# A change to a kernel

A Trainium2 kernel in Tile for eight cores. Each change is traced through the code before it is run; then its result is given, and at the end why.

## The inputs

From the reference program:

~~~python
kernel_name = 'mk_xattn_ffn_d1_seqx_r8_9951dc'
~~~

The reference program's inputs, by name, type and shape, before any split over the cores:

~~~text
x: bfloat16 [32, 64, 128]
ctx_1024: bfloat16 [32, 64, 128]
L0_xattn_w_q: bfloat16 [128, 128]
L0_xattn_w_k: bfloat16 [128, 128]
L0_xattn_w_v: bfloat16 [128, 128]
L0_ffn_shared_w1: bfloat16 [512, 128]
L0_ffn_shared_w2: bfloat16 [128, 512]
L0_ffn_experts_w1: bfloat16 [8, 512, 128]
L0_ffn_experts_w2: bfloat16 [8, 128, 512]
L0_ffn_gate_w: bfloat16 [8, 128]
~~~

## The kernel

This version passes the check below.

~~~python
import concourse.bass as bass
from concourse import mybir
from concourse.libnrt import CoreAddress, get_dma_mask_from_physical, logical_to_physical_core_id
BF = mybir.dt.bfloat16
F32 = mybir.dt.float32
U32 = mybir.dt.uint32
ALU = mybir.AluOpType
ACT = mybir.ActivationFunctionType
AX = mybir.AxisListType
ENG = mybir.EngineType
def input_shard_spec():
    eight = ("core_a", "core_b", "hbm")
    return {"x": (eight, None, None), "ctx_1024": (eight, None, None)}
def kernel(tc, ins, outs):
    nc = tc.nc
    P, D, T, E, H, HT = 128, 128, 2, 8, 512, 4
    out = outs[0]
    x_d = ins["x"][:, :, :].rearrange("b s d -> (b s) d").rearrange("(t p) d -> p t d", p=P)
    c_d = ins["ctx_1024"][:, :, :].rearrange("b s d -> (b s) d").rearrange("(t p) d -> p t d", p=P)
    with tc.sbuf_pool(name="sb", bufs=1) as sb, tc.sbuf_pool(name="work", bufs=3) as wk, \
            tc.manual_schedule(engines={ENG.PE, ENG.Activation, ENG.DVE, ENG.Pool, ENG.SP}):
        def t_(shape, dt, name):
            return sb.tile(shape, dt, name=name)
        fps_cm = tc.psum_pool(name="fps", bufs=1)
        fps = fps_cm.__enter__()
        def front(name, shape, dt=F32):
            return fps.tile(shape, dt, name=name, tag="f", bufs=7)
        X = t_([P, T, D], BF, "X")
        cT = t_([P, 1, T * P], BF, "cT")
        wq = t_([P, D], BF, "wq")
        wkk = t_([P, D], BF, "wkk")
        wv = t_([P, D], BF, "wv")
        gw = t_([E, D], BF, "gw")
        w1s = t_([P, 1, H], BF, "w1s")
        w2s = t_([P, HT, D], BF, "w2s")
        w1d = ins["L0_ffn_experts_w1"][:, :, :].rearrange("e h d -> (e h) d")
        w2d = ins["L0_ffn_experts_w2"][:, :, :].rearrange("e d h -> (e d) h")
        G = 4
        w1T = [t_([P, 1, G * H], BF, f"w1T{g}") for g in range(E // G)]
        w2T = [t_([P, HT, G * D], BF, f"w2T{g}") for g in range(E // G)]
        ident = t_([P, P], BF, "ident")
        cen = t_([P, P], BF, "cen")
        mask = t_([P, P], BF, "mask")
        iota = t_([P, E], F32, "iota")
        eps1 = t_([P, 1], F32, "eps1")
        junk = t_([P, 256], BF, "junk")
        NEG = -1e30
        nc.sync.dma_start(out=X[:], in_=x_d)
        nc.sync.dma_start(out=wq[:], in_=ins["L0_xattn_w_q"][:, :])
        nc.sync.dma_start_transpose(out=cT[:], in_=ins["ctx_1024"][:, :, :].rearrange("b s d -> (b s) d"))
        nc.gpsimd.dma_start(out=wkk[:], in_=ins["L0_xattn_w_k"][:, :])
        nc.scalar.preload_act_table_set("natural_log_exp_and_others")
        nc.sync.dma_start_transpose(out=w1s[:], in_=ins["L0_ffn_shared_w1"][:, :])
        nc.sync.dma_start_transpose(out=w1T[0][:], in_=w1d[0:G * H, :])
        nc.sync.dma_start_transpose(out=w2s[:], in_=ins["L0_ffn_shared_w2"][:, :])
        nc.sync.dma_start_transpose(out=w2T[0][:], in_=w2d[0:G * D, :])
        nc.sync.dma_start_transpose(out=w1T[1][:], in_=w1d[G * H:2 * G * H, :])
        nc.sync.dma_start_transpose(out=w2T[1][:], in_=w2d[G * D:2 * G * D, :])
        nc.vector.memset(junk[:], 0.0)
        nc.vector.memset(ident[:], 0.0)
        nc.vector.memset(eps1[:], 1e-5 * D)
        nc.vector.memset(mask[:], 0.0)
        nc.gpsimd.affine_select(out=ident[:], in_=ident[:], compare_op=ALU.not_equal, fill=1.0, base=0, pattern=[[-1, P]], channel_multiplier=1)
        nc.gpsimd.dma_start(out=wv[:], in_=ins["L0_xattn_w_v"][:, :])
        nc.gpsimd.affine_select(out=mask[:], in_=mask[:], compare_op=ALU.is_ge, fill=NEG, base=0, pattern=[[-1, P]], channel_multiplier=1)
        nc.gpsimd.memset(mask[64:128, 0:64], NEG)
        nc.gpsimd.dma_start(out=gw[:], in_=ins["L0_ffn_gate_w"][:, :])
        nc.gpsimd.iota(iota[:], pattern=[[1, E]], base=0, channel_multiplier=0, allow_small_or_imprecise_dtypes=True)
        nc.vector.tensor_scalar_add(cen[:], ident[:], -1.0 / D)
        xtp = front("xtp", [P, T, P], BF)
        dum = fps.tile([P, 512], F32, name="dum", tag="d", bufs=1)
        def spin(n, w=P):
            for _ in range(n):
                nc.tensor.matmul(dum[:, 0:w], lhsT=junk[:, 0:P], rhs=junk[:, 0:w], start=True, stop=True)
        def stats(st, mv, src):
            nc.vector.bn_stats(out=st, in_=src)
            nc.vector.bn_aggr(out=mv, in_=st)
        st1 = t_([P, T, 6], F32, "st1")
        mv1 = t_([P, T, 2], F32, "mv1")
        rs = t_([P, T], F32, "rs")
        lnv = t_([P, T], F32, "lnv")
        wqc = t_([P, P], BF, "wqc")
        xT = t_([P, T, P], BF, "xT")
        qT = t_([P, T, P], BF, "qT")
        kT = t_([P, T, P], BF, "kT")
        V = t_([P, T, P], BF, "V")
        spin(6, 256)
        wqcp = front("wqcp", [P, P])
        ktp = [front(f"ktp{t}", [P, P]) for t in range(T)]
        qtp = [front(f"qtp{t}", [P, P]) for t in range(T)]
        S0 = front("S0", [P, P])
        for t in range(T):
            nc.tensor.transpose(xtp[:, t, :], X[:, t, :], ident[:])
        nc.tensor.matmul(wqcp[:], lhsT=cen[:], rhs=wq[:], start=True, stop=True)
        nc.tensor.matmul(S0[:], lhsT=ident[:], rhs=mask[:], start=True, stop=False)
        for t in range(T):
            nc.vector.bn_stats(out=st1[:, t, :], in_=X[:, t, :])
        nc.vector.tensor_copy(xT[:, 0, :], xtp[:, 0, :])
        for t in range(T):
            nc.vector.bn_aggr(out=mv1[:, t, :], in_=st1[:, t, :])
        nc.scalar.copy(wqc[:], wqcp[:])
        nc.scalar.copy(xT[:, 1, :], xtp[:, 1, :])
        nc.scalar.activation(lnv[:], mv1[:, :, 1], ACT.Ln, bias=eps1[:], scale=float(D))
        S1 = front("S1", [P, P])
        S = [S0, S1]
        vp = front("vp", [P, T, P])
        nc.tensor.matmul(ktp[0][:], lhsT=wkk[:], rhs=cT[:, 0, 0:P], start=True, stop=True)
        nc.tensor.matmul(qtp[0][:], lhsT=wqc[:], rhs=xT[:, 0, :], start=True, stop=True)
        nc.tensor.matmul(ktp[1][:], lhsT=wkk[:], rhs=cT[:, 0, P:2 * P], start=True, stop=True)
        nc.tensor.matmul(qtp[1][:], lhsT=wqc[:], rhs=xT[:, 1, :], start=True, stop=True)
        for t in range(T):
            nc.vector.tensor_copy(kT[:, t, :], ktp[t][:])
            nc.scalar.copy(qT[:, t, :], qtp[t][:])
            if t == 0:
                nc.scalar.activation(rs[:], lnv[:], ACT.Exp, scale=-0.5)
        nrs = t_([P, T], F32, "nrs")
        nc.vector.tensor_scalar_mul(nrs[:], rs[:], -1.0)
        nc.tensor.matmul(S0[:], lhsT=qT[:, 0, :], rhs=kT[:, 0, :], start=False, stop=True)
        nc.tensor.matmul(S1[:], lhsT=ident[:], rhs=mask[:], start=True, stop=False)
        nc.tensor.matmul(S1[:], lhsT=qT[:, 1, :], rhs=kT[:, 1, :], start=False, stop=True)
        for t in range(T):
            nc.tensor.matmul(vp[:, t, :], lhsT=cT[:, 0, t * P:(t + 1) * P], rhs=wv[:], start=True, stop=True)
        spin(5)
        nmr = t_([P, T], F32, "nmr")
        pr = t_([P, T, P], BF, "pr")
        sm = t_([P, T], F32, "sm")
        low = t_([P, P], F32, "low")
        for t in range(T):
            nc.vector.tensor_scalar(low[:], S[t][:], nrs[:, t:t + 1], 3e38, ALU.mult, ALU.min, accum_out=nmr[:, t:t + 1])
        nc.scalar.activation(pr[:, 0, :], S[0][:], ACT.Exp, bias=nmr[:, 0:1], scale=rs[:, 0:1], accum_out=sm[:, 0:1])
        nc.scalar.copy(V[:], vp[:])
        nc.scalar.activation(pr[:, 1, :], S[1][:], ACT.Exp, bias=nmr[:, 1:2], scale=rs[:, 1:2], accum_out=sm[:, 1:2])
        ri = t_([P, T], F32, "ri")
        smb = t_([P, 1], BF, "smb")
        e2 = t_([P, 1], F32, "e2")
        dg = t_([P, P], BF, "dg")
        pT = t_([P, T, P], BF, "pT")
        x2 = t_([P, T, P], F32, "x2")
        st2 = t_([P, T, 6], F32, "st2")
        mv2 = t_([P, T, 2], F32, "mv2")
        r2 = t_([P, T], F32, "r2")
        xn = t_([P, T, P], BF, "xn")
        xnT = t_([P, T, P], BF, "xnT")
        ptp = [front(f"ptp{t}", [P, P], BF) for t in range(T)]
        op1 = front("op1", [P, P])
        gwp = front("gwp", [P, E], BF)
        z0 = front("z0", [P, P])
        gT = t_([P, E], BF, "gT")
        nc.tensor.transpose(ptp[0][:], pr[:, 0, :], ident[:])
        nc.vector.tensor_scalar_mul(dg[:], ident[:], sm[:, 0:1])
        nc.vector.tensor_copy(pT[:, 0, :], ptp[0][:])
        nc.tensor.transpose(gwp[:], gw[:], ident[0:E, 0:E])
        nc.scalar.copy(gT[:], gwp[:])
        spin(1)
        nc.tensor.matmul(z0[:], lhsT=dg[:], rhs=X[:, 0, :], start=True, stop=False)
        spin(1)
        nc.tensor.matmul(z0[:], lhsT=pT[:, 0, :], rhs=V[:, 0, :], start=False, stop=True)
        nc.tensor.transpose(ptp[1][:], pr[:, 1, :], ident[:])
        nc.scalar.copy(pT[:, 1, :], ptp[1][:])
        nc.vector.tensor_copy(smb[:], sm[:, 0:1])
        nc.vector.tensor_scalar(e2[:], smb[:], smb[:], 1e-5, ALU.mult, ALU.mult)
        nc.vector.reciprocal(ri[:, 0:1], smb[:])
        spin(5)
        nc.tensor.matmul(op1[:], lhsT=pT[:, 1, :], rhs=V[:, 1, :], start=True, stop=True)
        spin(7)
        fps_cm.__exit__(None, None, None)
        stats(st2[:, 0, :], mv2[:, 0, :], z0[:])
        nc.vector.reciprocal(ri[:, 1:2], sm[:, 1:2])
        nc.vector.tensor_scalar_mul(x2[:, 0, :], z0[:], ri[:, 0:1])
        nc.vector.scalar_tensor_tensor(x2[:, 1, :], op1[:], ri[:, 1:2], X[:, 1, :], ALU.mult, ALU.add)
        mhalf = t_([P, 1], F32, "mhalf")
        ve = t_([P, 1], F32, "ve")
        euler = t_([P, 1], F32, "euler")
        nc.gpsimd.memset(mhalf[:], -0.5)
        nc.gpsimd.memset(euler[:], 2.718281828459045)
        nc.scalar.activation(lnv[:, 0:1], mv2[:, 0, 1:2], ACT.Ln, bias=e2[:])
        nc.scalar.activation(r2[:, 0:1], lnv[:, 0:1], ACT.Exp, scale=-0.5)
        nc.scalar.preload_act_table_set("silu_and_others")
        nc.vector.tensor_scalar(xn[:, 0, :], z0[:], mv2[:, 0, 0:1], r2[:, 0:1], ALU.subtract, ALU.mult)
        nc.vector.bn_stats(out=st2[:, 1, :], in_=x2[:, 1, :])
        nc.vector.bn_aggr(out=mv2[:, 1, :], in_=st2[:, 1, :])
        nc.vector.tensor_scalar_add(ve[:], mv2[:, 1, 1:2], 1e-5)
        nc.gpsimd.tensor_tensor(r2[:, 1:2], ve[:], mhalf[:], op=ALU.pow)
        every = [[t_([P // 2, 4, 2, D], BF, f"every{t}{g}") for g in range(2)] for t in range(T)]
        with tc.psum_pool(name="ps", bufs=1) as ps:
            def big(name, shape, dt=F32):
                return ps.tile(shape, dt, name=name, tag="h", bufs=3)
            def small(name, shape, dt=F32):
                return ps.tile(shape, dt, name=name, tag="a", bufs=2)
            xnp0 = small("xnp0", [P, P], BF)
            nc.tensor.transpose(xnp0[:], xn[:, 0, :], ident[:])
            h_of = {i: big(f"h{i}", [P, 2, HT, P]) for i in range(2)}
            for k in range(HT):
                nc.tensor.matmul(h_of[1][:, 1, k, :], lhsT=junk[:, 0:P], rhs=junk[:, 0:P], start=True, stop=True)
            nc.vector.tensor_copy(xnT[:, 0, :], xnp0[:])
            nc.vector.tensor_scalar(xn[:, 1, :], x2[:, 1, :], mv2[:, 1, 0:1], r2[:, 1:2], ALU.subtract, ALU.mult)
            lgp = [None, None]
            def logits(t):
                lgp[t] = small(f"lgp{t}", [P, E])
                nc.tensor.matmul(lgp[t][:], lhsT=xnT[:, t, :], rhs=gT[:], start=True, stop=True)
            m8 = t_([P, T, 8], F32, "m8")
            i8 = t_([P, T, 8], U32, "i8")
            idf = t_([P, T, 2], F32, "idf")
            df = t_([P, T], F32, "df")
            ex = t_([P, T], F32, "ex")
            ex1 = t_([P, T], F32, "ex1")
            ga = t_([P, T, 2, E], F32, "ga")
            gs = t_([P, T, E], F32, "gs")
            gates = t_([P, T, E], F32, "gates")
            lg = t_([P, T, E], F32, "lg")
            def route_lg(t):
                nc.vector.tensor_copy(lg[:, t, :], lgp[t][:])
            def route_a(t):
                nc.vector.tensor_tensor(df[:, t:t + 1], m8[:, t, 1:2], m8[:, t, 0:1], op=ALU.subtract)
                nc.vector.max_index(i8[:, t, :], m8[:, t, :], lg[:, t, :])
            def route_exp(t):
                nc.gpsimd.tensor_tensor(ex[:, t:t + 1], euler[:], df[:, t:t + 1], op=ALU.pow)
            def route_hot(t):
                eng = nc.vector if t == 0 else nc.gpsimd
                eng.tensor_copy(idf[:, t, :], i8[:, t, 0:2])
                for k in range(2):
                    eng.tensor_scalar(ga[:, t, k, :], iota[:], idf[:, t, k:k + 1], None, ALU.is_equal)
            def route_b(t):
                nc.vector.tensor_scalar_add(ex1[:, t:t + 1], ex[:, t:t + 1], 1.0)
                nc.vector.scalar_tensor_tensor(gs[:, t, :], ga[:, t, 1, :], ex[:, t:t + 1], ga[:, t, 0, :], ALU.mult, ALU.add)
                nc.vector.reciprocal(ex1[:, t:t + 1], ex1[:, t:t + 1])
                nc.vector.tensor_scalar_mul(gates[:, t, :], gs[:, t, :], ex1[:, t:t + 1])
            groups = [[(0, -1)], [(0, 0), (0, 1)], [(0, 2), (0, 3)], [(1, -1), (1, 0)], [(1, 1), (1, 2)],
                      [(1, 3)], [(0, 4), (0, 5)], [(0, 6), (0, 7)], [(1, 4), (1, 5)], [(1, 6)], [(1, 7)]]
            acc = t_([P, T, D], F32, "acc")
            y = [t_([P, D], BF, f"y{t}") for t in range(T)]
            s_of, o_of = {}, {}
            n = len(groups)
            def up(i, only=None):
                if i not in h_of:
                    h_of[i] = big(f"h{i}", [P, 2, HT, P])
                h = h_of[i]
                for j, (t, e) in enumerate(groups[i]):
                    if only is not None and j != only:
                        continue
                    for k in range(HT):
                        if e < 0:
                            w = w1s[:, 0, k * P:(k + 1) * P]
                        else:
                            o = (e % G) * H + k * P
                            w = w1T[e // G][:, 0, o:o + P]
                        nc.tensor.matmul(h[:, j, k, :], lhsT=w, rhs=xnT[:, t, :], start=True, stop=True)
            def silu(i):
                m = len(groups[i])
                s = wk.tile([P, 2, HT, P], BF, name=f"s{i}", tag="s")
                nc.scalar.activation(s[:, 0:m], h_of[i][:, 0:m], ACT.Silu)
                s_of[i] = s
            def down(i):
                m = len(groups[i])
                if i == n - 3:
                    o = [small(f"o{i}a", [P, D])[:], big(f"o{i}b", [P, D])[:]]
                elif i == n - 1:
                    o = [big(f"o{i}", [P, D])[:]]
                else:
                    ot = small(f"o{i}", [P, 2, D])
                    o = [ot[:, j, :] for j in range(m)]
                for j, (t, e) in enumerate(groups[i]):
                    for k in range(HT):
                        if e < 0:
                            w = w2s[:, k, :]
                        else:
                            w = w2T[e // G][:, k, (e % G) * D:(e % G + 1) * D]
                        nc.tensor.matmul(o[j], lhsT=s_of[i][:, j, k, :], rhs=w, start=(k == 0), stop=(k == HT - 1))
                o_of[i] = o
            def fold(i, only=None):
                for j, (t, e) in enumerate(groups[i]):
                    if only is not None and j != only:
                        continue
                    o = o_of[i][j]
                    a = acc[:, t, :]
                    if e < 0:
                        nc.vector.tensor_add(a, o, x2[:, t, :])
                    else:
                        nc.vector.scalar_tensor_tensor(y[t][:] if e == E - 1 else a, o, gates[:, t, e:e + 1], a, ALU.mult, ALU.add)
            xnp1 = small("xnp1", [P, P], BF)
            seen = t_([P, 1], F32, "seen")
            up(0)
            silu(0)
            up(1)
            silu(1)
            logits(0)
            route_lg(0)
            up(2, 0)
            nc.tensor.transpose(xnp1[:], xn[:, 1, :], ident[:])
            up(2, 1)
            nc.vector.max(m8[:, 0, :], lg[:, 0, :])
            nc.vector.tensor_copy(xnT[:, 1, :], xnp1[:])
            route_a(0)
            route_exp(0)
            silu(2)
            down(0)
            logits(1)
            route_lg(1)
            route_hot(0)
            fold(0)
            route_b(0)
            for i in range(n):
                if i > 0:
                    down(i)
                if i + 3 < n:
                    up(i + 3)
                    silu(i + 3)
                if i == 3:
                    route_b(1)
                if i == n - 1:
                    nc.vector.tensor_copy(seen[:], o_of[i][0][:, 0:1])
                if i == 1:
                    nc.vector.max(m8[:, 1, :], lg[:, 1, :])
                    fold(i, 0)
                    route_a(1)
                    route_exp(1)
                    route_hot(1)
                    fold(i, 1)
                elif i > 1:
                    fold(i)
            out_v = out[:, :, :].rearrange("b s d -> (b s) d").rearrange("(g r t a b) d -> t g a r (b d)", g=2, r=4, t=T, b=2)
            with tc.collective(replica_groups=[list(range(8))], shared_outs=[e[:] for es in every for e in es], sems=2 * T) as cc:
                for arm in tc.SwitchCoreId([ENG.Pool, ENG.SP], n=128):
                    me = arm.logical % 8
                    here = int(arm) % 128
                    def core(r):
                        return logical_to_physical_core_id(arm.logical - me + r, arm.node_id_4)
                    to = CoreAddress.from_physical(core(0))
                    engines = get_dma_mask_from_physical(here, core(0))
                    g = me // 4
                    for t in range(T):
                        sem = cc.sems[2 * t + g].sem
                        pieces = [([y[t][p:p + 1, :]], [bass.Dst(every[t][g][p // 2:p // 2 + 1, me % 4, p % 2, :], rid=to.rid, pnc=to.pnc, write_sem=sem)]) for p in range(P)]
                        cc.remote_dma_fused([bass.RemoteDMATransfer(dma_engine_mask=engines, pieces=pieces)])
                    if me == 0:
                        for t in range(T):
                            for g in range(2):
                                n_in = sum(get_dma_mask_from_physical(core(4 * g + r), here).bit_count() for r in range(4))
                                cc.wait_inc(cc.sems[2 * t + g], n_in, acquire=[every[t][g][:]])
                                eng = nc.gpsimd if g == 1 else nc.sync
                                eng.dma_start(out=out_v[t, g], in_=every[t][g][:].rearrange("a r b d -> a r (b d)"))
~~~

## The check

Each version is built for the chip and then run in the instruction-level simulator with its race detector on. The run must end, and the outputs must be finite and agree with the reference within bounds. A version can fail by a data race, a semaphore race, a deadlock, NaN or inf, wrong values, a read of memory that it has not written, or a refusal by the build. The simulator fills memory that was never written with NaN and refuses most reads of bytes that still belong to an earlier tile. Tile gives a tile its slot at its first write; tiles of one tag take their slots in the order in which the code first writes them, while other ready work may be reordered; a deadlock over slots is found when the kernel is built.

## Change 1, to the kernel above

~~~diff
--- before.py
+++ after.py
@@ -215,18 +215,19 @@
                 nc.vector.max_index(i8[:, t, :], m8[:, t, :], lg[:, t, :])
             def route_exp(t):
                 nc.gpsimd.tensor_tensor(ex[:, t:t + 1], euler[:], df[:, t:t + 1], op=ALU.pow)
+                nc.gpsimd.tensor_scalar_add(ex1[:, t:t + 1], ex[:, t:t + 1], 1.0)
             def route_hot(t):
                 eng = nc.vector if t == 0 else nc.gpsimd
                 eng.tensor_copy(idf[:, t, :], i8[:, t, 0:2])
                 for k in range(2):
                     eng.tensor_scalar(ga[:, t, k, :], iota[:], idf[:, t, k:k + 1], None, ALU.is_equal)
             def route_b(t):
-                nc.vector.tensor_scalar_add(ex1[:, t:t + 1], ex[:, t:t + 1], 1.0)
+                nc.vector.reciprocal(ex1[:, t:t + 1], ex1[:, t:t + 1])
                 nc.vector.scalar_tensor_tensor(gs[:, t, :], ga[:, t, 1, :], ex[:, t:t + 1], ga[:, t, 0, :], ALU.mult, ALU.add)
-                nc.vector.reciprocal(ex1[:, t:t + 1], ex1[:, t:t + 1])
+            def route_c(t):
                 nc.vector.tensor_scalar_mul(gates[:, t, :], gs[:, t, :], ex1[:, t:t + 1])
-            groups = [[(0, -1)], [(0, 0), (0, 1)], [(0, 2), (0, 3)], [(1, -1), (1, 0)], [(1, 1), (1, 2)],
-                      [(1, 3)], [(0, 4), (0, 5)], [(0, 6), (0, 7)], [(1, 4), (1, 5)], [(1, 6)], [(1, 7)]]
+            groups = [[(0, -1)], [(0, 0), (0, 1)], [(0, 2), (1, -1)], [(0, 3), (1, 0)], [(1, 1), (1, 2)], [(1, 3)],
+                      [(0, 4), (1, 4)], [(0, 5), (0, 6)], [(0, 7), (1, 5)], [(1, 6)], [(1, 7)]]
             acc = t_([P, T, D], F32, "acc")
             y = [t_([P, D], BF, f"y{t}") for t in range(T)]
             s_of, o_of = {}, {}
@@ -254,7 +255,7 @@
                 m = len(groups[i])
                 if i == n - 3:
                     o = [small(f"o{i}a", [P, D])[:], big(f"o{i}b", [P, D])[:]]
-                elif i == n - 1:
+                elif i > n - 3:
                     o = [big(f"o{i}", [P, D])[:]]
                 else:
                     ot = small(f"o{i}", [P, 2, D])
@@ -297,26 +298,27 @@
             logits(1)
             route_lg(1)
             route_hot(0)
+            nc.vector.max(m8[:, 1, :], lg[:, 1, :])
+            route_b(0)
+            route_a(1)
             fold(0)
-            route_b(0)
+            route_c(0)
+            route_exp(1)
+            route_hot(1)
             for i in range(n):
                 if i > 0:
                     down(i)
                 if i + 3 < n:
                     up(i + 3)
                     silu(i + 3)
-                if i == 3:
-                    route_b(1)
                 if i == n - 1:
                     nc.vector.tensor_copy(seen[:], o_of[i][0][:, 0:1])
-                if i == 1:
-                    nc.vector.max(m8[:, 1, :], lg[:, 1, :])
+                if i == 2:
                     fold(i, 0)
-                    route_a(1)
-                    route_exp(1)
-                    route_hot(1)
+                    route_b(1)
                     fold(i, 1)
-                elif i > 1:
+                    route_c(1)
+                elif i > 0:
                     fold(i)
             out_v = out[:, :, :].rearrange("b s d -> (b s) d").rearrange("(g r t a b) d -> t g a r (b d)", g=2, r=4, t=T, b=2)
             with tc.collective(replica_groups=[list(range(8))], shared_outs=[e[:] for es in every for e in es], sems=2 * T) as cc:
~~~

### Trace

1. Hunks in order.
 - `route_exp`: a new GpSimd op writes `ex1[:, t]` from `ex[:, t]`.
 - `route_b`/`route_c`: the VectorE add goes, `reciprocal` moves to the front, and the `gates` product moves to `route_c`.
 - `groups`: new pairing of (token, expert), with n still 11. It decides which `xnT[:, t, :]` each `up(i, j)` reads, and the `acc` order.
 - `down`: `i > n - 3` sends o9 as well as o10 to tag "h"; o8 keeps its own branch.
 - Before the loop: `max` for t=1, `route_b(0)`, `route_a(1)`, `fold(0)`, `route_c(0)`, `route_exp(1)`, `route_hot(1)`.
 - In the loop: the i == 3 `route_b(1)` and the i == 1 routing go; i == 2 becomes fold, `route_b(1)`, fold, `route_c(1)`; other i > 0 fold whole.

2. `route_exp(0)`: `ex` is written by `nc.gpsimd.tensor_tensor(... ALU.pow)`, then GpSimd reads it into `ex1`. Both are SBUF [128,1] F32, so no PSUM operand reaches GpSimd. The read follows its write in code, so Tile tracks the dependency; partition p is also served by the same Q7 core in both. `route_b(0)` on VectorE then reads `ex1`, written by `route_exp(0)` ahead of `silu(2)`. For t=1, `route_exp(1)` stands before the loop and `route_b(1)` at i=2. No gap here.

3. `route_c`: is `gs` written before `gates`? `route_b(0)` writes `gs[:, 0]` from `ga` (`route_hot(0)`, just above) and `ex`; then come `fold(0)` and `route_c(0)`. For t=1, `route_hot(1)` reads `i8[:, 1, 0:2]`, written by `route_a(1)`'s `max_index`, whose `m8` comes from the moved `max` and whose `lg` comes from `route_lg(1)`. Every name has its writer first.

4. Coverage of `groups`. Token 0: -1 (g0), 0,1 (g1), 2 (g2), 3 (g3), 4 (g6), 5,6 (g7), 7 (g8). Token 1: -1 (g2), 0 (g3), 1,2 (g4), 3 (g5), 4 (g6), 5 (g8), 6 (g9), 7 (g10). All eighteen appear once; -1 comes first and 7 last per token, so `acc` starts with `tensor_add` and `y[t]` is written at the end.

5. Gate readiness. `fold(1)` needs `gates[:, 0]`: `route_c(0)` is before the loop. At i=2, j=0 is (0,2), which uses gates 0; j=1 is (1,-1), which uses none. `fold(3)` handles (1,0) and needs `gates[:, 1]`, written by `route_c(1)` at the end of i=2.

6. The unchanged prologue meets the new `groups`. Its order is: `up(0)`, `up(1)`, `logits(0)`, `up(2, 0)`, `nc.tensor.transpose(xnp1[:], xn[:, 1, :], ident[:])`, `up(2, 1)`, `nc.vector.max(m8[:, 0, :], ...)`, `nc.vector.tensor_copy(xnT[:, 1, :], xnp1[:])`. Which token does `up(2, 1)` take? `groups[2]` is now `[(0, 2), (1, -1)]`, so j=1 gives t=1, e=-1. Its four matmuls are `lhsT=w1s[:, 0, k*P:(k+1)*P]`, `rhs=xnT[:, 1, :]`, into `h[:, 1, k, :]`. Before the change j=1 was (0,3), which reads `xnT[:, 0, :]`.

7. Does anything write `xnT[:, 1, :]` before that point? `xnT` is a [128, 2, 128] BF tile of the bufs=1 pool with its own name. Its writers are `nc.vector.tensor_copy(xnT[:, 0, :], xnp0[:])`, covering the first 256 bytes per partition, and the copy from `xnp1`, covering the second 256 bytes. The second comes after `up(2, 1)` in code. No memset touches the tile, and `xT` is a different one. So bytes 256..511 of each partition have never been written when the matmul names them.

8. Could the dependency tracker turn the order round? It records hazards in code order: a read followed by a later write is write-after-read, so the copy is made to wait for the four matmuls. TensorE also starts its matmuls in program order; the Trainium skill's TensorE page allows only LDWEIGHTS to be pulled ahead. The read therefore precedes the write on every schedule. It needs nothing from the copy, so this is no cycle either: transpose, `up(2, 1)`, copy, `logits(1)` can all proceed.

9. What the read carries: never-written SBUF holds NaN in the simulator. `h2[:, 1]` would become NaN, then `silu(2)`, `o2`, `acc[:, 1]` through `tensor_add`, and finally `y[1]`. The NaN is a consequence; the faulty access is the matmul's read.

10. Slot order, since a build-time deadlock would come earlier. Tag "a", two slots, first writes: xnp0, lgp0, xnp1, o0, lgp1, o1, o2, ..., o7, o8a. xnp1 waits for the `xnT[:, 0]` copy; o0 for `route_lg(0)`; lgp1 for the `xnT[:, 1]` copy; o1 for `route_lg(1)`; o2 for `fold(0)`; o3 for `fold(1)` at i=1. Each releaser stands earlier in code, and for the later tiles here it is the `fold` two back, with `fold(i)` in trip i.

11. Tag "h", three slots of two banks: h1 takes its slot first through the junk matmuls, then h0, h2. h3 at i=0 needs a slot released by `silu(0)` or `silu(1)`, already issued. At i=8, o8b follows h10; `silu(8)` (i=5) has freed a slot. At i=9, o9 follows `silu(9)` (i=6); at i=10, o10 follows `silu(10)` (i=7). Six banks plus two for "a" make eight. No cycle and no space refusal.

12. PSUM flags: in `down(2)` both outputs share one bank, j=0 finishes its four k before j=1's `start=True`, and a `first_mm` clears bits, not data, so o[0] survives. The tail is unchanged: `seen` reads `o_of[10][0]`, [P, 128], and the collective reads `y`.

13. Weighing: the routing moves, slot orders and fold order all close. The one fault is `up(2, 1)` reading `xnT[:, 1, :]` ahead of its only writer, certain on every schedule. The forecast is a read of never-written memory at those matmuls; NaN in `acc[:, 1]` would be its trace further on, so E is the second possibility.

Verdict before the run: it reads memory that it has not written, or goes out of bounds (chance of passing: 3 in 100).

### Result

The version read memory that it had not written, or went out of bounds.

~~~text
concourse.bass_interp.WorkerFailure: Worker process crashed during simulation: 1 (exit code 1), 2 (exit code 1), 3 (exit code 1), 4 (exit code 1), 5 (exit code 1), 6 (exit code 1), 7 (exit code 1), 8 (exit code 1)
Worker 1 raised RuntimeError: Attempt to read data for sbuf tensor xnT_226 (id: 48) accessed memory that's uninitialized
(The other workers' errors are in this exception's `raised`, and on stderr.)
~~~

## Trying a fix

Step 7 already found this fault. The message's "sbuf tensor xnT_226" is the tile xnT: `up(2, 1)` now takes `(1, -1)` and reads `xnT[:, 1, :]` before its only writer. The message shows Worker 1's text only. A repair must put that writer first and keep the new groups.

~~~diff
--- before.py
+++ after.py
@@ -289,7 +289,7 @@
             up(2, 0)
             nc.tensor.transpose(xnp1[:], xn[:, 1, :], ident[:])
-            up(2, 1)
             nc.vector.max(m8[:, 0, :], lg[:, 0, :])
             nc.vector.tensor_copy(xnT[:, 1, :], xnp1[:])
+            up(2, 1)
             route_a(0)
             route_exp(0)
~~~

The four matmuls of `up(2, 1)` now follow the copy that fills `xnT[:, 1, :]`, and still precede `silu(2)`. The copy needs only the transpose, already issued on TensorE, so no cycle arises. `h2` keeps its place in tag "h", because `up(2, 0)` writes it first, and tag "a" is unchanged. The remaining risk is a fault in the moved routing or in o9's new slot, but both orders close. Chance of passing: 93 in 100.

The patched version passed the check.

The run confirms that `up(2, 1)` placed behind the copy passes the check; the patched version was not run on a chip. The patch cures the fault and keeps the whole change. It gives up having those matmuls between the transpose and its copy. The transpose and the copy could instead both stand ahead of `up(2, 0)`, which no run tested.

## Why change 1 failed

Two rules decide it: the check refuses a plain matmul's read of SBUF that nothing has written, and Tile orders a write that stands later in the code behind the read. Before the change the same prologue order was safe because `groups[2]` held `(0, 3)`, whose `xnT[:, 0, :]` was already written.

A chip would be harmed too (not run): the matmuls would take whatever bytes SBUF held, and the shared-expert term of the t=1 rows would be wrong in `acc[:, 1]` and `y[1]`.

The trace in hindsight. The forecast was right. Step 6 decided it by asking which token `up(2, 1)` takes under the new `groups`, and step 7 closed it by listing both writers of `xnT`. Step 8 rightly ruled out rescue by reordering and a cycle.

The result settles step 13's ranking, since the refusal is raised at the read, before NaN could spread. The trace named no second fault, and the patched version keeps the routing moves, the new `groups` and the `i > n - 3` branch, so its pass supports steps 2 to 5 and 10 to 12.

To carry over. When a change re-pairs entries of a table that unrolled code indexes, recompute what each fixed prologue call such as `up(2, 1)` now reads, and check that the write of that slice precedes the call in code.
